# A change to a kernel

A Trainium2 kernel in raw Bass. Each change is traced through the code before it is run; then its result is given, and at the end why.

## The inputs

The reference program's inputs, by name, type and shape:

~~~text
x: float32 [2500, 256]
src: int32 [40000]
dst: int32 [40000]
edge_type_8: int32 [40000]
L0_gnn_W1: float32 [8, 256, 256]
L0_gnn_self_w1: float32 [256, 256]
L0_gnn_b1: float32 [256]
L0_gnn_W2: float32 [8, 256, 256]
L0_gnn_self_w2: float32 [256, 256]
L0_gnn_b2: float32 [256]
L0_ffn_gate_w: float32 [256, 8]
L0_ffn_gate_b: float32 [8]
L0_ffn_w1: float32 [8, 256, 1024]
L0_ffn_b1: float32 [8, 1024]
L0_ffn_w2: float32 [8, 1024, 256]
L0_ffn_b2: float32 [8, 256]
~~~

## The kernel

This version passes the check below. Parts that the changes do not touch are left out, as marked.

~~~python
from contextlib import ExitStack
import numpy as np
import concourse.bass as bass
from concourse import mybir
F32 = mybir.dt.float32
I32 = mybir.dt.int32
U32 = mybir.dt.uint32
ALU = mybir.AluOpType
ACT = mybir.ActivationFunctionType
AX = mybir.AxisListType
N, D, R, E = 2500, 256, 8, 40000
P = 125
NK = N // P
H = D // 128
TERMS = R + 1
CHUNKS = E // P
GROUP_CHUNKS = 16
GROUPS = CHUNKS // GROUP_CHUNKS
WIN = 16
KEYS = R * WIN
GROUP_WIN = 152
WINDOW_PASSES = -(-N // WIN)
NPAD = ((WINDOW_PASSES - 1) * WIN + GROUP_WIN + 127) // 128 * 128
EDGE_TILE, EDGE_TILES = 80, 4
RING = 16
HOTS = 8
OFFSETS = 8
SUMS = 4
STAGE = 8
STAGES = GROUP_CHUNKS // STAGE
SPAN = GROUP_WIN * R * H
SUMMED_CREDIT = RING + 1
ADDED_CREDIT = SUMMED_CREDIT + 1
W_STEPS = R * H * H
SELF_BLOCKS = 5
SELF_COLS = N // SELF_BLOCKS
EPS = 1e-5
EXPERTS, FF = 8, 1024
FT = FF // 128
CAP = -(-5 * N // (4 * EXPERTS))
SLOT_TILE, SLOT_TILES = 98, 4
SLOTS = SLOT_TILE * SLOT_TILES
assert RING == GROUP_CHUNKS and CAP <= SLOTS and GROUPS % 2 == 0 and RING % STAGE == 0 and GROUP_CHUNKS % RING == 0
B2_AT = EXPERTS * FT
GNN_AT = B2_AT + EXPERTS * H
BIASES = GNN_AT + 2 * H
NO_ROW = 8192
FLT_MAX = 3.4028234663852886e38
NAN_INF_TO = 10000.0
def w_steps_after(u):
    first, slots = 1, GROUP_CHUNKS - 3
    done = lambda v: min(W_STEPS, max(0, (v - first) * W_STEPS // slots))
    return range(done(u), done(u + 1))
def build(nc, io, out):
    with ExitStack() as ctx:
        def sb(name, shape, dt=F32):
            return ctx.enter_context(nc.sbuf_tensor(name, shape, dt))
        def sem(name):
            return ctx.enter_context(nc.semaphore(name))
        table = [nc.dram_tensor(f"table{l}", (N, D), F32, kind="Internal").ap() for l in range(2)]
        disp = nc.dram_tensor("dispatched", (EXPERTS * SLOTS, 2 * D), F32, kind="Internal").ap()
        slot_map = nc.dram_tensor("slot_map", (EXPERTS * SLOTS, 2), U32, kind="Internal").ap()
        rows = sb("rows", [P, NK, 2, D])
        f_rows, x_rows = rows[:, :, 0, :], rows[:, :, 1, :]
        cols = [sb(f"cols{i}", [128, H, NPAD]) for i in range(2)]
        accum = sb("accum", [128, 2 * SPAN])
        weights = [sb(f"weights{l}", [128, H, TERMS, D]) for l in range(2)]
        ring = sb("ring", [P, RING, D])
        hot = sb("hot", [P, HOTS, KEYS])
        ring_flat = ring[:, :, :].rearrange("p q d -> p (q d)")
        edges_i = ring_flat[:EDGE_TILE, 0:1500].bitcast(I32).rearrange("q (j t e) -> q j t e", j=3, t=EDGE_TILES)
        edges_f = ring_flat[:EDGE_TILE, 1500:3000].rearrange("q (j t e) -> q j t e", j=3, t=EDGE_TILES)
        edges_t = sb("edges_t", [P, 3, CHUNKS + GROUP_CHUNKS])
        spans = sb("spans", [EDGE_TILE, 2, EDGE_TILES])
        low, spread, place_in_group = (ring_flat[0:1, 3000 + i * CHUNKS:3000 + (i + 1) * CHUNKS] for i in range(3))
        first_start = sb("first_start", [1, CHUNKS])[:, :]
        flag = sb("flag", [1, 16])
        start_row = sb("start_row", [1, CHUNKS])
        off_f = sb("off_f", [1, CHUNKS])
        off_i = sb("off_i", [1, CHUNKS], I32)
        base_i = sb("base_i", [1, GROUPS], I32)
        passes_i = sb("passes_i", [1, 1], I32)
        key = sb("key", [P, CHUNKS + HOTS])
# ... lines 84 to 118 left out
        def slot_tiles(flat, at):
            return flat[:SLOT_TILE, at:at + SLOT_TILES * D].rearrange("p (j d) -> p j d", j=SLOT_TILES)
# ... lines 121 to 127 left out
        bank = [ctx.enter_context(nc.psum_tensor(f"bank{i}", [128, 512], F32)) for i in range(8)]
        chunk_sum = [bank[4 + i][:, 0:H * KEYS].rearrange("p (h k) -> p h k", h=H) for i in range(SUMS)]
        edges_in, gate_in, bias_in = sem("edges_in"), sem("gate_in"), sem("bias_in")
        x_in = [sem(f"x_in{i}") for i in range(4)]
        weights_in = [sem("weights_in0"), sem("weights_in1")]
        consts = sem("consts")
        dve_consts = sem("dve_consts")
# ... lines 135 to 146 left out
        L = []
        for l in range(2):
            s = lambda name: sem(f"{name}_{l}")
            L.append(dict(
                table_in=s("table_in"), rows_out=s("rows_out"), starts=s("starts"), starts_wide=s("starts_wide"),
                keyed=s("keyed"), staged=s("staged"), slot=[s(f"slot{q}") for q in range(RING)],
                hot=s("hot"), summed=s("summed"), added=s("added"), zeroed=s("zeroed"), w_done=s("w_done"),
                w_added=s("w_added"), self_done=s("self_done"), self_out=s("self_out"), cols_in=s("cols_in"),
                complete=s("complete"), relu=s("relu"), back=s("back"), back_a=s("back_a"), back_v=s("back_v"),
                claimed=s("claimed")))
        logits_done, scores_ready, exps_ready = sem("logits_done"), sem("scores_ready"), sem("exps_ready")
        totals_ready, before_ready = sem("totals_ready"), sem("before_ready")
        slots_ready, info_ready = sem("slots_ready"), sem("info_ready")
        pair = lambda name: [sem(f"{name}0"), sem(f"{name}1")]
        ew1_in, ew2_in, slot_rows_in, slot_res_in, info_in = map(
            pair, ("ew1_in", "ew2_in", "slot_rows_in", "slot_res_in", "info_in"))
        slots_turned, slot_cols_v, slot_cols_a = sem("slots_turned"), sem("slot_cols_v"), sem("slot_cols_a")
        mid_done, mid_a, mid_v = sem("mid_done"), sem("mid_a"), sem("mid_v")
        y_done, y_cols_in = sem("y_done"), sem("y_cols_in")
        y_turned, y_scaled, y_range, y_result, y_sent = (
            sem("y_turned"), sem("y_scaled"), sem("y_range"), sem("y_result"), pair("y_sent"))
        def passes_of(eng):
            eng.wait_ge(passes_ready, 1)
            return eng.value_load(passes_i[0:1, 0:1], min_val=1, max_val=WINDOW_PASSES)
        def strided_cols(buf, h, k0, nk):
            return buf[:, h, 0:N].rearrange("c (p k) -> c k p", k=NK)[:, k0:k0 + nk, :]
        block = ctx.enter_context(nc.Block())
        @block.sync
        def _(sp):
            x_v = io["x"].rearrange("(p k) d -> p k d", k=NK)
            for i in range(4):
                sp.dma_start(x_rows[:, 5 * i:5 * i + 5, :], x_v[:, 5 * i:5 * i + 5, :]).then_inc(x_in[i], 16)
            sp.dma_start(bias_rows[0:B2_AT, :], io["L0_ffn_b1"].rearrange("e (t c) -> (e t) c", c=128))\
              .then_inc(bias_in, 16)
            sp.dma_start(bias_rows[B2_AT:GNN_AT, :], io["L0_ffn_b2"].rearrange("e (h c) -> (e h) c", c=128))\
              .then_inc(bias_in, 16)
            for l in range(2):
                at = GNN_AT + H * l
                sp.dma_start(bias_rows[at:at + H, :], io[f"L0_gnn_b{l + 1}"].rearrange("(h c) -> h c", c=128))\
                  .then_inc(bias_in, 16)
            def load_weights(l):
                for h in range(H):
                    sp.dma_start(weights[l][:, h, 0:R, :],
                                 io[f"L0_gnn_W{l + 1}"][:, h * 128:h * 128 + 128, :].rearrange("r c o -> c r o"))\
                      .then_inc(weights_in[l], 16)
                    sp.dma_start(weights[l][:, h, R, :], io[f"L0_gnn_self_w{l + 1}"][h * 128:h * 128 + 128, :])\
                      .then_inc(weights_in[l], 16)
            t_v = table[0].rearrange("(p k) d -> p k d", k=NK)
            for i in range(5):
# ... lines 196 to 216 left out
            def load_w1(e, v):
                sp.dma_start(ew1[v], io["L0_ffn_w1"][bass.ds(e, 1), :, :].rearrange("a (h c) f -> c (a h) f", c=128))\
                  .then_inc(ew1_in[v], 16)
            def load_w2(e, v):
                sp.dma_start(ew2[v], io["L0_ffn_w2"][bass.ds(e, 1), :, :].rearrange("a (t c) d -> c (a t) d", c=128))\
                  .then_inc(ew2_in[v], 16)
            def slot_part(e, part):
                return disp[bass.ds(e * SLOTS, SLOTS), part * D:(part + 1) * D].rearrange(
                    "(p j) d -> p j d", j=SLOT_TILES)
            def load_info(e, v):
                sp.dma_start(slot_info[v][:, :, :], slot_map[bass.ds(e * SLOTS, SLOTS), :].rearrange(
                    "(p j) w -> p j w", j=SLOT_TILES)).then_inc(info_in[v], 16)
# ... lines 229 to 256 left out
        def _(pool):
# ... lines 258 to 275 left out
            def normalise(nth):
                pool.wait_ge(norm_ready, nth)
                for k in range(3, NK, 4):
                    pool.tensor_scalar(f_rows[:, k, :], x_rows[:, k, :], ln[:, 0, k:k + 1], ln[:, 4, k:k + 1],
                                       ALU.subtract, ALU.mult).then_inc(rows_ready_p, 1)
            normalise(1)
            for l in range(2):
                S = L[l]
                passes = passes_of(pool)
                with pool.Fori(0, passes) as k:
                    with pool.Fori(0, GROUPS) as g:
                        for u in range(GROUP_CHUNKS):
                            q = u % RING
                            if u % STAGE == 0:
                                pool.wait_ge(S["staged"], k * (GROUPS * STAGES) + g * STAGES + (u // STAGE + 1))
                                pool.wait_ge(S["summed"],
                                             k * CHUNKS + g * GROUP_CHUNKS + (u + STAGE + SUMMED_CREDIT - RING))
                                pool.sem_inc(S["claimed"], 1)
                                pool.wait_ge(S["table_in"], 5 * 16)
                            pool.indirect_dma_start(
                                ring[:, q, :], None, table[l],
                                bass.IndirectOffsetOnAxis(ap=stage[:, u // STAGE, u % STAGE:u % STAGE + 1], axis=0),
                            ).then_inc(S["slot"][q], 16)
            normalise(2)
            def to_slots(dest, source, done):
                for k in range(NK):
                    pool.indirect_dma_start(
                        dest, bass.IndirectOffsetOnAxis(ap=slot_to[:, k:k + 1], axis=0), source(k), None,
                        bounds_check=EXPERTS * SLOTS - 1, oob_is_err=False).then_inc(done, 16)
            pool.wait_ge(disp_zero, (2 * EXPERTS + 1) * 16)
            pool.wait_ge(slots_ready, 1)
# ... lines 307 to 309 left out
            for k in range(NK):
                pool.indirect_dma_start(
                    out, bass.IndirectOffsetOnAxis(ap=token_over[:, k:k + 1], axis=0), x_rows[:, k, :], None,
                    bounds_check=N - 1, oob_is_err=False).then_inc(over_out, 16)
            def send(half, v):
                e = half * 2 + v
# ... lines 316 to 323 left out
                for j in range(SLOT_TILES):
                    pool.indirect_dma_start(
                        out, bass.IndirectOffsetOnAxis(ap=slot_info[v][:, j, 0:1], axis=0), y_out[v][:, j, :], None,
                        bounds_check=N - 1, oob_is_err=False).then_inc(y_sent[v], 16)
            with pool.Fori(0, EXPERTS // 2) as half:
                for v in range(2):
# ... lines 330 to 334 left out
        def _(act):
            for j, name in enumerate(("dst", "edge_type_8", "src")):
                act.dma_start(edges_i[:, j, :, :],
                              io[name].rearrange("(t q e) -> q t e", q=EDGE_TILE, e=P)).then_inc(edges_in, 16)
            act.wait_ge(edges_in, 3 * 16)
            for j in range(3):
                nc.scalar.activation(edges_f[:, j], edges_i[:, j], ACT.Copy).then_inc(edges_as_f, 1)
            act.wait_ge(edges_turned, 3)
            nc.scalar.activation(edges_t[:, 0, 0:CHUNKS], bank[4][:P, 0:CHUNKS], ACT.Copy).then_inc(edges_copied, 1)
            nc.scalar.activation(edges_t[:, 1, 0:CHUNKS], bank[5][:P, 0:CHUNKS], ACT.Copy, scale=float(WIN), bias=1.0)\
                .then_inc(edges_copied, 1)
            nc.scalar.activation(edges_t[:, 2, CHUNKS:], bank[6][:P, 0:GROUP_CHUNKS], ACT.Copy)
            nc.scalar.activation(edges_t[:, 2, 0:CHUNKS], bank[6][:P, 0:CHUNKS], ACT.Copy).then_inc(edges_copied, 1)
            act.drain()
            def stage_indices(l, c, s):
                nc.scalar.activation(stage[:, s, :], edges_t[:, 2, bass.ds(c, STAGE)], ACT.Copy)\
                    .then_inc(L[l]["staged"], 1)
            def clear_accum(l, odd):
                nc.scalar.activation(
                    accum[:, bass.ds(odd * SPAN, SPAN)].rearrange("c (a b) -> c a b", b=GROUP_WIN),
                    zeros[:, None, 0:GROUP_WIN].to_broadcast([128, R * H, GROUP_WIN]), ACT.Copy)\
                    .then_inc(L[l]["zeroed"], 1)
            for s in range(STAGES):
                stage_indices(0, s * STAGE, s)
            act.wait_ge(consts, 1)
            clear_accum(0, 0)
            act.wait_ge(bias_turned, 1)
            nc.scalar.activation(bias_cols[:, :], bank[3][:, 0:BIASES], ACT.Copy)\
                .then_inc(bias_copied, 1)
            act.wait_ge(var_ready, 1)
            nc.scalar.activation(ln[:, 3, :], ln[:, 2, :], ACT.Sqrt).then_inc(std_ready, 1)
            def turned_out(first, count, per, dest):
                for i in range(count):
                    act.wait_ge(turned, first + i + 1)
                    nc.scalar.activation(dest(i), bank[4 + (first + i) % 4][:, 0:4 * per]
                                         .rearrange("c (k p) -> c k p", k=4), ACT.Copy).then_inc(turned_used, 1)
            def dest_cols(buf):
                return lambda i: strided_cols(buf, i % H, 4 * (i // H), 4)
            turned_out(0, 5 * H, P, dest_cols(cols[0]))
            for l in range(2):
                S = L[l]
                act.wait_ge(bias_copied, 1)
                at = GNN_AT + H * l
                for i in range(SELF_BLOCKS * H):
                    b, h = i // H, i % H
                    act.wait_ge(S["self_done"], i + 1)
                    nc.scalar.activation(cols[1 - l][:, h, b * SELF_COLS:(b + 1) * SELF_COLS],
                                         bank[4 + i % 4][:, 0:SELF_COLS], ACT.Identity,
                                         bias=bias_cols[:, at + h:at + h + 1]).then_inc(S["self_out"], 1)
                passes = passes_of(act)
                with act.Fori(0, passes) as k:
                    with act.Fori(0, GROUPS) as g:
                        for s in range(STAGES):
                            act.wait_ge(S["slot"][(s + 1) * STAGE - 1], k * (GROUPS * 16) + g * 16 + 16)
                            stage_indices(l, g * GROUP_CHUNKS + (GROUP_CHUNKS + s * STAGE), s)
                        act.wait_ge(S["w_done"], k * (GROUPS * H) + g * H + 2 * H)
                        clear_accum(l, (g + 1) % 2)
                if l == 0:
                    for i in range(0, NK // 2, 2):
                        act.wait_ge(S["back"], i + 1)
                        nc.scalar.activation(f_rows[:, 2 * i:2 * i + 2, :],
                                             bank[4 + i % 4][:P, :].rearrange("p (k d) -> p k d", k=2), ACT.Relu)\
                            .then_inc(S["back_a"], 1)
                    for s in range(STAGES):
                        stage_indices(1, s * STAGE, s)
                    clear_accum(1, 0)
                    act.wait_ge(S["back"], NK // 2)
                    nc.scalar.activation(cols[1][:, 1, 0:N], cols[1][:, 1, 0:N], ACT.Relu).then_inc(S["relu"], 1)
            act.drain().then_inc(clears_done, 1)
            act.wait_ge(var_ready, 2)
            nc.scalar.activation(ln[:, 3, :], ln[:, 2, :], ACT.Sqrt).then_inc(std_ready, 1)
            turned_out(5 * H, 5 * H, P, dest_cols(cols[1]))
            act.wait_ge(scores_ready, 1)
            nc.scalar.activation(lg[:, 1], lg[:, 0], ACT.Exp).then_inc(exps_ready, 1)
            def expert(half, v, first):
                e = half * 2 + v
                act.wait_ge(slots_turned, e * H + 2)
                nc.scalar.activation(slot_cols[v][:, 1, :], bank[5][:, 0:SLOTS], ACT.Copy).then_inc(slot_cols_a, 1)
                for t in range(0, FT, 2):
                    act.wait_ge(mid_done, e * FT + (t + 1))
                    nc.scalar.activation(hmid[v][:, t, :], bank[0][:, 0:SLOTS], ACT.Relu,
                                         bias=bias_cols[:, bass.ds(e * FT + t, 1)]).then_inc(mid_a, 1)
                if not first:
                    scale(half - (1 - v), 1 - v)
                for h in range(H):
                    act.wait_ge(y_done, e * H + (h + 1))
                    nc.scalar.activation(y_cols[v][:, h, :], bank[6 + h][:, 0:SLOTS], ACT.Identity,
                                         bias=bias_cols[:, bass.ds(B2_AT + e * H + h, 1)]).then_inc(y_cols_in, 1)
            def scale(half, v):
                e = half * 2 + v
                act.wait_ge(info_in[v], half * 16 + 16)
                for j in range(SLOT_TILES):
                    act.wait_ge(y_turned, e * 2 + (j // 2 + 1))
                    nc.scalar.activation(y_raw[v][:, j, :], bank[2 + j // 2][:SLOT_TILE, j % 2 * D:(j % 2 + 1) * D],
                                         ACT.Copy, scale=slot_info[v][:, j, 1:2].bitcast(F32)).then_inc(y_scaled, 1)
            expert(0, 0, True)
            expert(0, 1, False)
            with act.Fori(1, EXPERTS // 2) as half:
# ... lines 433 to 436 left out
        def _(pe):
            pe.wait_ge(consts, 1)
            for j in range(3):
                pe.wait_ge(edges_as_f, j + 1)
                for t in range(EDGE_TILES):
                    last = nc.tensor.transpose(bank[4 + j][:P, t * EDGE_TILE:(t + 1) * EDGE_TILE], edges_f[:, j, t, :],
                                               ident[0:EDGE_TILE, 0:EDGE_TILE])
                last.then_inc(edges_turned, 1)
            pe.wait_ge(spans_done, 1)
            for m in range(2):
                for t in range(EDGE_TILES):
                    last = nc.tensor.matmul(bank[m][0:1, t * EDGE_TILE:(t + 1) * EDGE_TILE], spans[:, m, t:t + 1],
                                            ident[0:EDGE_TILE, 0:EDGE_TILE], start=True, stop=True)
            last.then_inc(spans_turned, 1)
            pe.wait_ge(bias_in, 4 * 16)
            nc.tensor.transpose(bank[3][:, 0:BIASES], bias_rows[:, :], ident[0:BIASES, 0:BIASES])\
                .then_inc(bias_turned, 1)
            def turn_rows(first, rows, ready):
                for i in range(5 * H):
                    k0, h, n = 4 * (i // H), i % H, first + i
                    pe.wait_ge(rows_ready, ready * (NK // 4 * 3) + k0 // 4 * 3 + 3)
                    pe.wait_ge(rows_ready_p, ready * (NK // 4) + k0 // 4 + 1)
                    if i >= 4:
                        pe.wait_ge(turned_used, n - 3)
                    for j in range(4):
                        last = nc.tensor.transpose(bank[4 + n % 4][:, j * P:(j + 1) * P],
                                                   rows[:, k0 + j, h * 128:(h + 1) * 128], ident[0:P, 0:P])
                    last.then_inc(turned, 1)
            pe.wait_ge(edges_copied, 3)
            turn_rows(0, f_rows, 0)
            for l in range(2):
                S = L[l]
                pe.sem_inc(S["summed"], SUMMED_CREDIT)
                pe.sem_inc(S["w_done"], 2 * H)
                feats = cols[l]
                if l == 0:
                    pe.wait_ge(turned_used, 5 * H)
                else:
                    pe.wait_ge(L[0]["relu"], 2)
                    pe.wait_ge(L[0]["back_a"], 5)
                    pe.wait_ge(L[0]["back_v"], 5)
                pe.wait_ge(weights_in[l], 2 * H * 16)
                for i in range(SELF_BLOCKS * H):
                    b, ho = i // H, i % H
                    if i >= 4:
                        pe.wait_ge(S["self_out"], i - 3)
                    for h in range(H):
                        last = nc.tensor.matmul(bank[4 + i % 4][:, 0:SELF_COLS],
                                                weights[l][:, h, R, ho * 128:(ho + 1) * 128],
                                                feats[:, h, b * SELF_COLS:(b + 1) * SELF_COLS],
                                                start=(h == 0), stop=(h == H - 1))
                    last.then_inc(S["self_done"], 1)
                pe.wait_ge(S["self_out"], SELF_BLOCKS * H)
                def weight_step(k, g, w):
                    ho, r, h = w // (R * H), w % (R * H) // H, w % H
                    if w == 0:
                        pe.wait_ge(S["added"], k * CHUNKS + g * GROUP_CHUNKS + ADDED_CREDIT)
                    if r == h == 0:
                        pe.wait_ge(S["w_added"], k * (GROUPS * H) + (g - 1) * H + (ho + 1))
                    at = ((g - 1) % 2) * SPAN + (h * R + r) * GROUP_WIN
                    ins = nc.tensor.matmul(bank[2 + ho][:, 0:GROUP_WIN], weights[l][:, h, r, ho * 128:(ho + 1) * 128],
                                           accum[:, bass.ds(at, GROUP_WIN)],
                                           start=(r == h == 0), stop=(w % (R * H) == R * H - 1))
                    if w % (R * H) == R * H - 1:
                        ins.then_inc(S["w_done"], 1)
                def group(k, g, first=False):
                    chunks = pe.snap(k * CHUNKS + g * GROUP_CHUNKS)
                    hots = pe.snap(k * (CHUNKS + HOTS) + g * GROUP_CHUNKS)
                    gathers = pe.snap(k * (GROUPS * 16) + g * 16)
                    for u in range(GROUP_CHUNKS):
                        q = u % RING
                        pe.wait_ge(S["slot"][q], gathers + 16)
                        pe.wait_ge(S["hot"], hots + (u + 1))
                        pe.wait_ge(S["added"], chunks + (u + ADDED_CREDIT - SUMS + 1))
                        for h in range(H):
                            last = nc.tensor.matmul(chunk_sum[u % SUMS][:, h, :], ring[:, q, h * 128:(h + 1) * 128],
                                                    hot[:, u % HOTS, :], start=True, stop=True)
                        last.then_inc(S["summed"], 1)
                        if not first:
                            for w in w_steps_after(u):
                                weight_step(k, g, w)
                passes = passes_of(pe)
                with pe.Fori(0, passes) as k:
                    pe.wait_ge(S["starts"], k + 1)
                    nc.tensor.matmul(bank[0][:P, 0:CHUNKS], ones[0:1, 0:P], start_row[0:1, :], start=True, stop=True)\
                        .then_inc(S["starts_wide"], 1)
                    group(k, 0, first=True)
                    with pe.Fori(1, GROUPS) as g:
                        group(k, g)
                    for w in range(W_STEPS):
                        weight_step(k, GROUPS, w)
                res = cols[1 - l]
                pe.wait_ge(S["complete"], 1)
                for i in range(NK // 2):
                    if i >= 4:
                        if l == 0 and i % 2 == 0:
                            pe.wait_ge(S["back_a"], (i - 4) // 2 + 1)
                        elif l == 0:
                            pe.wait_ge(S["back_v"], (i - 4) // 2 + 1)
                        else:
                            pe.wait_ge(S["back_v"], i - 3)
                    for j in range(4):
                        k0, h = 2 * i + j // H, j % H
                        last = nc.tensor.transpose(bank[4 + i % 4][:P, j * 128:(j + 1) * 128],
                                                   strided_cols(res, h, k0, 1)[:, 0, :], ident[:, :])
                    last.then_inc(S["back"], 1)
            pe.wait_ge(L[1]["back_v"], NK // 2)
            turn_rows(5 * H, f_rows, 1)
            pe.wait_ge(turned_used, 2 * 5 * H)
            pe.wait_ge(gate_in, 2 * 16)
            for k in range(NK):
                for h in range(H):
                    last = nc.tensor.matmul(bank[2][:P, k * EXPERTS:(k + 1) * EXPERTS],
                                            strided_cols(cols[1], h, k, 1)[:, 0, :], gate_w[:, h, :],
                                            start=(h == 0), stop=(h == H - 1))
            last.then_inc(logits_done, 1)
            pe.wait_ge(totals_ready, 1)
            nc.tensor.matmul(bank[3][:P, 0:EXPERTS], tri[:, :], counts[:, :, NK - 1], start=True, stop=True)\
                .then_inc(before_ready, 1)
            def turn_slots(half, v):
                e = half * 2 + v
                pe.wait_ge(slot_rows_in[v], half * 16 + 16)
                for h in range(H):
                    pe.wait_ge(slot_cols_a if h else slot_cols_v, e + 1)
                    for j in range(SLOT_TILES):
                        last = nc.tensor.transpose(bank[4 + h][:, j * SLOT_TILE:(j + 1) * SLOT_TILE],
                                                   slot_rows[v][:, j, h * 128:(h + 1) * 128],
                                                   ident[0:SLOT_TILE, 0:SLOT_TILE])
                    last.then_inc(slots_turned, 1)
            def turn_back(half, v):
                e = half * 2 + v
                pe.wait_ge(y_cols_in, e * H + H)
                if not (isinstance(e, int) and e == 0):
                    pe.wait_ge(y_scaled, e * SLOT_TILES)
                for j in range(SLOT_TILES):
                    for h in range(H):
                        at = j % 2 * D + h * 128
                        last = nc.tensor.transpose(bank[2 + j // 2][:SLOT_TILE, at:at + 128],
                                                   y_cols[v][:, h, j * SLOT_TILE:(j + 1) * SLOT_TILE], ident[:, :])
                    if j % 2:
                        last.then_inc(y_turned, 1)
            def expert(half, v, first=False, last_one=False):
                e = half * 2 + v
                pe.wait_ge(slot_cols_v, e + 2)
                pe.wait_ge(slot_cols_a, e + 2)
                pe.wait_ge(ew1_in[v], half * 16 + 16)
                for t in range(FT):
                    pe.wait_ge(mid_v if t % 2 else mid_a, e * (FT // 2) + (t // 2 + 1))
                    for h in range(H):
                        last = nc.tensor.matmul(bank[t % 2][:, 0:SLOTS], ew1[v][:, h, t * 128:(t + 1) * 128],
                                                slot_cols[v][:, h, :], start=(h == 0), stop=(h == H - 1))
                    last.then_inc(mid_done, 1)
                if not first:
                    turn_back(half - (1 - v), 1 - v)
# ... lines 591 to 595 left out
                for ho in range(H):
                    if not first:
                        pe.wait_ge(y_cols_in, e * H)
                    for t in range(FT):
                        last = nc.tensor.matmul(bank[6 + ho][:, 0:SLOTS], ew2[v][:, t, ho * 128:(ho + 1) * 128],
                                                hmid[v][:, t, :], start=(t == 0), stop=(t == FT - 1))
                    last.then_inc(y_done, 1)
            turn_slots(0, 0)
            expert(0, 0, first=True)
# ... lines 605 to 612 left out
        def _(dve):
            V = nc.vector
# ... lines 615 to 621 left out
            def layer_norm(nth, arrived):
# ... lines 623 to 646 left out
                for k in range(NK):
                    if k % 4 != 3:
                        V.tensor_scalar(f_rows[:, k, :], x_rows[:, k, :], ln[:, 0, k:k + 1], ln[:, 4, k:k + 1],
                                        ALU.subtract, ALU.mult).then_inc(rows_ready, 1)
            layer_norm(1, lambda k: dve.wait_ge(x_in[k // 5], 16))
            dve.wait_ge(spans_turned, 1)
            V.tensor_copy(low, bank[0][0:1, 0:CHUNKS])
            def by_group(v):
                return v.rearrange("a (g c) -> a g c", c=GROUP_CHUNKS)
            def of_first(v):
                return by_group(v)[:, :, 0:1].to_broadcast([1, GROUPS, GROUP_CHUNKS])
# ... lines 658 to 679 left out
            for l in range(2):
                S = L[l]
# ... lines 682 to 685 left out
                def windows(k):
                    dve.drain()
                    V.tensor_scalar(start_row[:, :], first_start, moved, None, ALU.add).then_inc(S["starts"], 1)
                    dve.drain()
                    V.tensor_tensor(moved, moved, step, ALU.add)
                    V.tensor_tensor(by_group(off_f[:, :]), by_group(start_row[:, :]), of_first(start_row[:, :]),
                                    ALU.subtract)
                    V.tensor_copy(base_i[:, :], by_group(start_row[:, :])[:, :, 0])
                    dve.drain()
                    V.tensor_copy(off_i[:, :], off_f[:, :])
                    dve.wait_ge(edges_copied, 3)
                    dve.wait_ge(S["starts_wide"], k + 1)
                    V.tensor_tensor(key_t[:, 0, :], edges_t[:, 0, 0:CHUNKS], bank[0][:P, 0:CHUNKS], ALU.subtract)
                    dve.drain()
                    V.tensor_tensor(key_t[:, 1, :], key_t[:, 0, :], edges_t[:, 1, 0:CHUNKS], ALU.add)
                    V.tensor_scalar(key_t[:, 2, :], key_t[:, 0, :], 0.0, None, ALU.is_ge)
                    dve.drain()
                    V.scalar_tensor_tensor(key_t[:, 2, :], key_t[:, 0, :], float(WIN), key_t[:, 2, :],
                                           ALU.is_lt, ALU.mult)
                    dve.drain()
                    V.tensor_tensor(key_t[:, 1, :], key_t[:, 1, :], key_t[:, 2, :], ALU.mult)
                    dve.drain()
                    V.tensor_scalar(key[:, 0:CHUNKS], key_t[:, 1, :], -1.0, None, ALU.add)
                    dve.drain()
                def one_hot(c, u):
                    V.tensor_scalar(hot[:, u % HOTS, :], key_iota[:, :], key[:, bass.ds(c, 1)],
                                    None, ALU.is_equal).then_inc(S["hot"], 1)
                def add_chunk(chunks, buf, off, u):
                    at = accum[:, bass.ds(buf, SPAN)].rearrange("c (h r n) -> c h r n", h=H, r=R)\
                        [:, :, :, bass.ds(off, WIN)]
                    dve.wait_ge(S["summed"], chunks + (u + SUMMED_CREDIT + 1))
                    dve.wait_ge(S["added"], chunks + (u + ADDED_CREDIT))
                    V.tensor_tensor(at, chunk_sum[u % SUMS].rearrange("c h (r n) -> c h r n", r=R), at, ALU.add)\
                        .then_inc(S["added"], 1)
                def add_weighted(k, g, ho):
                    base = dve.value_load(base_i[0:1, bass.ds(g - 1, 1)], min_val=0, max_val=NPAD - GROUP_WIN)
                    at = res[:, ho, bass.ds(base, GROUP_WIN)]
                    dve.wait_ge(S["w_done"], k * (GROUPS * H) + g * H + (ho + 3))
                    dve.wait_ge(S["w_added"], k * (GROUPS * H) + g * H + ho)
                    V.tensor_tensor(at, bank[2 + ho][:, 0:GROUP_WIN], at, ALU.add).then_inc(S["w_added"], 1)
                def group(k, g, first=False):
                    chunks = dve.snap(k * CHUNKS + g * GROUP_CHUNKS)
                    column = dve.snap(g * GROUP_CHUNKS)
                    buf = dve.snap((g % 2) * SPAN)
                    for u in range(GROUP_CHUNKS):
                        if u % OFFSETS == 0:
                            dve.load(off_regs, off_i[0:1, bass.ds(column + u, OFFSETS)])
                            offs = [dve.snap(r, min_val=0, max_val=GROUP_WIN - WIN) for r in off_regs]
                        if u == 0:
                            dve.wait_ge(S["zeroed"], k * GROUPS + g + 1)
                        add_chunk(chunks, buf, offs[u % OFFSETS], u)
                        one_hot(column + (u + HOTS), u)
                        if not first and u in (GROUP_CHUNKS // 2 + 1, GROUP_CHUNKS - 1):
                            add_weighted(k, g, int(u == GROUP_CHUNKS - 1))
                passes = passes_of(dve)
                dve.wait_ge(S["self_out"], SELF_BLOCKS * H)
                with dve.Fori(0, passes) as k:
                    windows(k)
                    for u in range(HOTS):
                        one_hot(u, u)
                    group(k, 0, first=True)
                    with dve.Fori(1, GROUPS) as g:
                        group(k, g)
                    for ho in range(H):
                        add_weighted(k, GROUPS, ho)
                dve.drain().then_inc(S["complete"], 1)
                if l == 0:
                    for i in range(1, NK // 2, 2):
                        dve.wait_ge(S["back"], i + 1)
                        V.tensor_scalar(f_rows[:, 2 * i:2 * i + 2, :],
                                        bank[4 + i % 4][:P, :].rearrange("p (k d) -> p k d", k=2), 0.0, None, ALU.max)\
                            .then_inc(S["back_v"], 1)
                    dve.wait_ge(S["back"], NK // 2)
                    V.tensor_scalar(res[:, 0, 0:N], res[:, 0, 0:N], 0.0, None, ALU.max).then_inc(S["relu"], 1)
                else:
                    for i in range(NK // 2):
                        dve.wait_ge(S["back"], i + 1)
                        V.tensor_tensor(x_rows[:, 2 * i:2 * i + 2, :], x_rows[:, 2 * i:2 * i + 2, :],
                                        bank[4 + i % 4][:P, :].rearrange("p (k d) -> p k d", k=2), ALU.add)\
                            .then_inc(S["back_v"], 1)
            layer_norm(2, lambda k: dve.wait_ge(L[1]["back_v"], k // 2 + 1))
            wide = [P, NK, EXPERTS]
            dve.wait_ge(logits_done, 1)
            dve.wait_ge(gate_in, 2 * 16)
            V.tensor_tensor(lg[:, 0], bank[2][:P, 0:NK * EXPERTS].rearrange("p (k e) -> p k e", k=NK),
                            gate_b[:, None, :].to_broadcast(wide), ALU.add)
            dve.drain()
            V.tensor_reduce(tok[:, 0, :], lg[:, 0], AX.X, ALU.max)
            dve.drain()
            V.tensor_tensor(lg[:, 0], lg[:, 0], tok[:, 0, :, None].to_broadcast(wide), ALU.subtract)\
                .then_inc(scores_ready, 1)
            dve.wait_ge(exps_ready, 1)
# ... lines 778 to 780 left out
            dve.drain()
            V.tensor_tensor(lg[:, 2], lg[:, 1], tok[:, 2, :, None].to_broadcast(wide), ALU.mult)
            dve.drain()
            best = tok[:, 3, :]
            V.tensor_reduce(best, lg[:, 2], AX.X, ALU.max)
            dve.drain()
            V.tensor_tensor(lg[:, 3], lg[:, 2], tok[:, 3, :, None].to_broadcast(wide), ALU.is_equal)
            dve.drain()
            V.scalar_tensor_tensor(lg[:, 0], e_iota[:, None, :].to_broadcast(wide), float(-EXPERTS), lg[:, 3],
                                   ALU.add, ALU.mult)
            dve.drain()
# ... lines 792 to 800 left out
            for e in range(EXPERTS):
                last = V.tensor_tensor_scan(counts[:, e, :], picked[:, e, :], zeros[:P, 0:NK], 0.0, ALU.add, ALU.add)
            last.then_inc(totals_ready, 1)
            dve.wait_ge(before_ready, 1)
            place = lg[:, 1].rearrange("p k e -> p (k e)").rearrange("p (e k) -> p e k", e=EXPERTS)
# ... lines 806 to 832 left out
            def result(half, v):
# ... lines 834 to 844 left out
                V.tensor_tensor(y_out[v], y_out[v], slot_res[v], ALU.add).then_inc(y_result, 1)
            def expert(half, v, first):
                e = half * 2 + v
                dve.wait_ge(slots_turned, e * H + 1)
                V.tensor_copy(slot_cols[v][:, 0, :], bank[4][:, 0:SLOTS]).then_inc(slot_cols_v, 1)
                for t in range(1, FT, 2):
                    dve.wait_ge(mid_done, e * FT + (t + 1))
                    V.tensor_scalar(hmid[v][:, t, :], bank[1][:, 0:SLOTS],
                                    bias_cols[:, bass.ds(e * FT + t, 1)], 0.0, ALU.add, ALU.max).then_inc(mid_v, 1)
                if not first:
                    result(half - (1 - v), 1 - v)
# ... lines 856 to 863 left out
INPUTS = ["x", "src", "dst", "edge_type_8", "L0_gnn_W1", "L0_gnn_self_w1", "L0_gnn_b1", "L0_gnn_W2",
          "L0_gnn_self_w2", "L0_gnn_b2", "L0_ffn_gate_w", "L0_ffn_gate_b", "L0_ffn_w1", "L0_ffn_b1",
          "L0_ffn_w2", "L0_ffn_b2"]
SHAPES = {"x": (N, D), "src": (E,), "dst": (E,), "edge_type_8": (E,),
# ... lines 868 to 871 left out
def declare(nc):
    io = {n: nc.dram_tensor(f"in_{n}", SHAPES[n], I32 if n in ("src", "dst", "edge_type_8") else F32,
                            kind="ExternalInput").ap() for n in INPUTS}
    build(nc, io, nc.dram_tensor("out", (N, D), F32, kind="ExternalOutput").ap())
def kernel(**inputs):
    import concourse.bacc as bacc
    from concourse.bass_utils import run_bass_kernel_spmd
    nc = bacc.Bacc("TRN2", target_bir_lowering=False, num_devices=1)
    declare(nc)
    arrays = {f"in_{n}": np.ascontiguousarray(inputs[n]) for n in INPUTS}
    return run_bass_kernel_spmd(nc, [arrays], core_ids=[0]).results[0]["out"]
~~~

## The check

Each version is built for the chip and then run in the instruction-level simulator with its race detector on. The run must end, and the outputs must be finite and agree with the reference within bounds. A version can fail by a data race, a semaphore race, a deadlock, NaN or inf, wrong values, a read of memory that it has not written, or a refusal by the build. The simulator fills memory that was never written with NaN and refuses most reads of bytes that still belong to an earlier tile. The race detector takes semaphore waits and drains, with what follows from them, as order. Queue order serves between TensorE's matmuls and transposes, except in the row-tile case below; on another engine it does not order a compute instruction's write after an earlier compute instruction's read, whatever the distance. It also counts as data races, when nothing orders them, two engines on one PSUM bank and 32-partition quadrant, reads included; two matmuls from different row tiles of one tiling mode into one bank and quadrant; and two Pool instructions in which different Q7 cores both read or both write the same 16 partitions, the cores being counted from each operand's start partition. A wait on an engine's compute instruction covers its earlier compute instructions. Most reads of SBUF or PSUM bytes last written under another tensor's name are refused, padding included.

## Change 1, to the kernel above

~~~diff
--- before.py
+++ after.py
@@ -34,12 +34,14 @@
 W_STEPS = R * H * H
 SELF_BLOCKS = 5
 SELF_COLS = N // SELF_BLOCKS
+SELF_AT = 4
 EPS = 1e-5
 EXPERTS, FF = 8, 1024
 FT = FF // 128
 CAP = -(-5 * N // (4 * EXPERTS))
 SLOT_TILE, SLOT_TILES = 98, 4
 SLOTS = SLOT_TILE * SLOT_TILES
+assert SELF_AT + SELF_BLOCKS * H <= GROUP_CHUNKS
 assert RING == GROUP_CHUNKS and CAP <= SLOTS and GROUPS % 2 == 0 and RING % STAGE == 0 and GROUP_CHUNKS % RING == 0
 B2_AT = EXPERTS * FT
 GNN_AT = B2_AT + EXPERTS * H
@@ -165,6 +167,8 @@
         y_done, y_cols_in = sem("y_done"), sem("y_cols_in")
         y_turned, y_scaled, y_range, y_result, y_sent = (
             sem("y_turned"), sem("y_scaled"), sem("y_range"), sem("y_result"), pair("y_sent"))
+        def in_register(eng, value):
+            return value if isinstance(value, int) else eng.snap(value)
         def passes_of(eng):
             eng.wait_ge(passes_ready, 1)
             return eng.value_load(passes_i[0:1, 0:1], min_val=1, max_val=WINDOW_PASSES)
@@ -373,22 +377,27 @@
             turned_out(0, 5 * H, P, dest_cols(cols[0]))
             for l in range(2):
                 S = L[l]
+                def ahead(k, g):
+                    for s in range(STAGES):
+                        act.wait_ge(S["slot"][(s + 1) * STAGE - 1], k * (GROUPS * 16) + g * 16 + 16)
+                        stage_indices(l, g * GROUP_CHUNKS + (GROUP_CHUNKS + s * STAGE), s)
+                    act.wait_ge(S["w_done"], k * (GROUPS * H) + g * H + 2 * H)
+                    clear_accum(l, (g + 1) % 2)
+                passes = passes_of(act)
+                ahead(0, 0)
                 act.wait_ge(bias_copied, 1)
                 at = GNN_AT + H * l
                 for i in range(SELF_BLOCKS * H):
                     b, h = i // H, i % H
                     act.wait_ge(S["self_done"], i + 1)
                     nc.scalar.activation(cols[1 - l][:, h, b * SELF_COLS:(b + 1) * SELF_COLS],
-                                         bank[4 + i % 4][:, 0:SELF_COLS], ACT.Identity,
+                                         bank[2 + i % 2][:, 0:SELF_COLS], ACT.Identity,
                                          bias=bias_cols[:, at + h:at + h + 1]).then_inc(S["self_out"], 1)
-                passes = passes_of(act)
-                with act.Fori(0, passes) as k:
+                with act.Fori(1, GROUPS) as g:
+                    ahead(0, g)
+                with act.Fori(1, passes) as k:
                     with act.Fori(0, GROUPS) as g:
-                        for s in range(STAGES):
-                            act.wait_ge(S["slot"][(s + 1) * STAGE - 1], k * (GROUPS * 16) + g * 16 + 16)
-                            stage_indices(l, g * GROUP_CHUNKS + (GROUP_CHUNKS + s * STAGE), s)
-                        act.wait_ge(S["w_done"], k * (GROUPS * H) + g * H + 2 * H)
-                        clear_accum(l, (g + 1) % 2)
+                        ahead(k, g)
                 if l == 0:
                     for i in range(0, NK // 2, 2):
                         act.wait_ge(S["back"], i + 1)
@@ -475,18 +484,16 @@
                     pe.wait_ge(L[0]["relu"], 2)
                     pe.wait_ge(L[0]["back_a"], 5)
                     pe.wait_ge(L[0]["back_v"], 5)
-                pe.wait_ge(weights_in[l], 2 * H * 16)
-                for i in range(SELF_BLOCKS * H):
+                def self_step(i):
                     b, ho = i // H, i % H
-                    if i >= 4:
-                        pe.wait_ge(S["self_out"], i - 3)
+                    if i >= 2:
+                        pe.wait_ge(S["self_out"], i - 1)
                     for h in range(H):
-                        last = nc.tensor.matmul(bank[4 + i % 4][:, 0:SELF_COLS],
+                        last = nc.tensor.matmul(bank[2 + i % 2][:, 0:SELF_COLS],
                                                 weights[l][:, h, R, ho * 128:(ho + 1) * 128],
                                                 feats[:, h, b * SELF_COLS:(b + 1) * SELF_COLS],
                                                 start=(h == 0), stop=(h == H - 1))
                     last.then_inc(S["self_done"], 1)
-                pe.wait_ge(S["self_out"], SELF_BLOCKS * H)
                 def weight_step(k, g, w):
                     ho, r, h = w // (R * H), w % (R * H) // H, w % H
                     if w == 0:
@@ -499,10 +506,10 @@
                                            start=(r == h == 0), stop=(w % (R * H) == R * H - 1))
                     if w % (R * H) == R * H - 1:
                         ins.then_inc(S["w_done"], 1)
-                def group(k, g, first=False):
-                    chunks = pe.snap(k * CHUNKS + g * GROUP_CHUNKS)
-                    hots = pe.snap(k * (CHUNKS + HOTS) + g * GROUP_CHUNKS)
-                    gathers = pe.snap(k * (GROUPS * 16) + g * 16)
+                def group(k, g, between=lambda u: None):
+                    chunks = in_register(pe, k * CHUNKS + g * GROUP_CHUNKS)
+                    hots = in_register(pe, k * (CHUNKS + HOTS) + g * GROUP_CHUNKS)
+                    gathers = in_register(pe, k * (GROUPS * 16) + g * 16)
                     for u in range(GROUP_CHUNKS):
                         q = u % RING
                         pe.wait_ge(S["slot"][q], gathers + 16)
@@ -512,19 +519,30 @@
                             last = nc.tensor.matmul(chunk_sum[u % SUMS][:, h, :], ring[:, q, h * 128:(h + 1) * 128],
                                                     hot[:, u % HOTS, :], start=True, stop=True)
                         last.then_inc(S["summed"], 1)
-                        if not first:
-                            for w in w_steps_after(u):
-                                weight_step(k, g, w)
-                passes = passes_of(pe)
-                with pe.Fori(0, passes) as k:
+                        between(u)
+                def self_steps(u):
+                    if u == SELF_AT:
+                        pe.wait_ge(weights_in[l], 2 * H * 16)
+                    if SELF_AT <= u < SELF_AT + SELF_BLOCKS * H:
+                        self_step(u - SELF_AT)
+                def one_pass(k, between=lambda u: None):
                     pe.wait_ge(S["starts"], k + 1)
                     nc.tensor.matmul(bank[0][:P, 0:CHUNKS], ones[0:1, 0:P], start_row[0:1, :], start=True, stop=True)\
                         .then_inc(S["starts_wide"], 1)
-                    group(k, 0, first=True)
+                    group(k, 0, between)
+                    if isinstance(k, int):
+                        pe.wait_ge(S["self_out"], SELF_BLOCKS * H)
                     with pe.Fori(1, GROUPS) as g:
-                        group(k, g)
+                        def weight_steps(u):
+                            for w in w_steps_after(u):
+                                weight_step(k, g, w)
+                        group(k, g, weight_steps)
                     for w in range(W_STEPS):
                         weight_step(k, GROUPS, w)
+                passes = passes_of(pe)
+                one_pass(0, self_steps)
+                with pe.Fori(1, passes) as k:
+                    one_pass(k)
                 res = cols[1 - l]
                 pe.wait_ge(S["complete"], 1)
                 for i in range(NK // 2):
@@ -724,9 +742,9 @@
                     dve.wait_ge(S["w_added"], k * (GROUPS * H) + g * H + ho)
                     V.tensor_tensor(at, bank[2 + ho][:, 0:GROUP_WIN], at, ALU.add).then_inc(S["w_added"], 1)
                 def group(k, g, first=False):
-                    chunks = dve.snap(k * CHUNKS + g * GROUP_CHUNKS)
-                    column = dve.snap(g * GROUP_CHUNKS)
-                    buf = dve.snap((g % 2) * SPAN)
+                    chunks = in_register(dve, k * CHUNKS + g * GROUP_CHUNKS)
+                    column = in_register(dve, g * GROUP_CHUNKS)
+                    buf = in_register(dve, (g % 2) * SPAN)
                     for u in range(GROUP_CHUNKS):
                         if u % OFFSETS == 0:
                             dve.load(off_regs, off_i[0:1, bass.ds(column + u, OFFSETS)])
@@ -738,16 +756,20 @@
                         if not first and u in (GROUP_CHUNKS // 2 + 1, GROUP_CHUNKS - 1):
                             add_weighted(k, g, int(u == GROUP_CHUNKS - 1))
                 passes = passes_of(dve)
-                dve.wait_ge(S["self_out"], SELF_BLOCKS * H)
-                with dve.Fori(0, passes) as k:
+                def one_pass(k):
                     windows(k)
                     for u in range(HOTS):
                         one_hot(u, u)
                     group(k, 0, first=True)
+                    if isinstance(k, int):
+                        dve.wait_ge(S["self_out"], SELF_BLOCKS * H)
                     with dve.Fori(1, GROUPS) as g:
                         group(k, g)
                     for ho in range(H):
                         add_weighted(k, GROUPS, ho)
+                one_pass(0)
+                with dve.Fori(1, passes) as k:
+                    one_pass(k)
                 dve.drain().then_inc(S["complete"], 1)
                 if l == 0:
                     for i in range(1, NK // 2, 2):
~~~

### Trace

1. Hunks in order.
 - Constants: `SELF_AT = 4`, with an assert that 4 + 10 <= 16.
 - `in_register`: a snap only for non-ints.
 - ACT: `ahead(k, g)` holds the old loop body. `ahead(0, 0)` now runs before the ten self evacuations, which read `bank[2 + i % 2]`. The loops become g = 1..19 of pass 0, then k from 1.
 - PE: `self_step` uses banks 2 and 3 with wait `i - 1`. The `weights_in` and `self_out` waits move into pass 0. `group` takes `between`, and pass 0 is peeled.
 - DVE: snaps go through `in_register`, the `self_out` wait moves after group 0, and pass 0 is peeled.

2. Constants: NK = 20, H = 2, CHUNKS = 320, GROUPS = 20, STAGES = 2, W_STEPS = 32, credits 17 and 18. `self_steps` fires at u = 4..13, so i = 0..9: all ten steps, none lost.

3. Does ACT stall for ever in `ahead(0, 0)`? It waits for slots 7 and 15 at 16, `w_done` at 4. Pool group 0 needs `staged` 1 and 2, which ACT issued earlier for each layer. It needs `summed` 9 and 17, covered by `pe.sem_inc(S["summed"], SUMMED_CREDIT)`. It also needs `table_in` 80. For layer 1 the table comes from `f_rows`, whose relu halves ACT and DVE make before this point. SP's waits are left out, and no printed line makes them depend on self steps. `w_done` 4 is the PE credit, issued at the top of the layer. So the wait ends without any self step.

4. Does PE stall? Chunks 0..3 need slots, `hot` 1..4 and `added` 15..18 (credits). Chunk 4 needs `added` 19, the first DVE add, which needs `zeroed` 1, `summed` 18 and DVE's windows; none of these needs `self_out`. At u = 4 and 5, i = 0 and 1 have no `self_out` wait. At u = 6, i = 2 waits for 1; at u = 13, i = 9 waits for 8. ACT gives these after `ahead(0, 0)`, which step 3 releases. PE's wait for 10 and DVE's wait for 10 then close. No cycle.

5. Group 1: Pool needs `staged` 3 and 4 (from `ahead(0, 0)`) and `summed` 25 and 33 (8 and 16 real sums); group 0 supplies them. DVE needs `zeroed` 2, also from `ahead(0, 0)`. PE's weight step 0 waits for `added` 34, 16 real adds. ACT `ahead(0, 1)` waits for `w_done` 6, met when group 1's two halves finish. Middle g = 10: `w_done` 24 = 4 + 20. Last g = 19: 42. Pass 1, g = 0: 44, after the tail `weight_step(k, GROUPS, w)`. All counts match the old ones.

6. Are banks 2 and 3 free for the first self step? In layer 0 bank 3 held the transposed biases. ACT read them before `turned_out`, and PE waits for `turned_used` 10, a later ACT instruction. In layer 1 their last reader is DVE's `add_weighted`; `pe.wait_ge(L[0]["relu"], 2)` takes in DVE's later relu. Inside the sequence i = 2 rewrites bank 2 after `self_out` 1 (i = 0 evacuated), and i = 3 rewrites bank 3 after 2. The one-bank rule of the Trainium skill (PSUM, bank × quadrant) holds. 500 fp32 fit the 512 of a bank.

7. Weight steps on banks 2 and 3 start in group 1, after `pe.wait_ge(S["self_out"], SELF_BLOCKS * H)`. Their `w_added` waits at g = 1 are 1 and 2. DVE's own wait in `add_weighted` at g = 1 is 2, so a credit of 2 is implied in left-out lines. At g = 2 the wait for 3 covers the first real read.

8. Does a chunk matmul clear a self sum's bits? The Trainium skill (PSUM) confines a `first_mm` clear to its own bank and quadrants. Chunk sums sit in banks 4..7, and each self step issues both its h matmuls together.

9. Banks 4..7 for chunks 0..3 in layer 0: the last readers are `turned_out`, waited for. In layer 1 they are the `back` evacuations, closed by `back_a` 5 and `back_v` 5. The removed PE wait guarded only the old self banks.

10. The early clear of accum half 1. In layer 1 its last reader is PE's tail of layer 0, `((20 - 1) % 2) * SPAN`. The PE credit is a bare `sem_inc`, and by the Trainium skill (PSUM, engine vs sequencer instructions) it does not by itself prove completion. ACT, however, has already passed `act.wait_ge(S["back"], NK // 2)` on later PE work, which covers PE reads; PE's `complete` wait covers the DVE writes. In layer 0 no printed line touches half 1 earlier.

11. DVE now runs windows and group 0 before `self_out`. It writes `start_row`, `key`, `hot` and accum half 0. Layer 0's PE reads of `hot` and `start_row` precede `back`, already waited for. `res` is first touched by `add_weighted` at g = 1, after the moved wait for 10, so ACT's writes to `cols[1 - l]` are ordered. The allocation of `key_t` is left out and rests on no printed line.

12. Weights: `pe.wait_ge(weights_in[l], 2 * H * 16)` at u = 4 precedes both the self and weight reads. `feats` is ready through the layer-top waits. ACT's overwrite of `cols[0]` in layer 1 follows `self_done`, hence all layer 0 reads.

13. Do int k and g build? `0 * CHUNKS + g * GROUP_CHUNKS` is int plus register expression, a form already used in `B2_AT + e * H + h`. With both ints, `chunks + ...` is a plain number, and `bass.ds(0, SPAN)` is static. `windows(0)` waits for 1. Closures `ahead`, `self_steps` and `weight_steps` are called within their own iteration of l, and each helper's `last` is local.

14. Is `Fori(1, passes)` safe with passes = 1? `passes_of` has `min_val=1`, so zero trips can occur, where the old loop always had one. All three engines use the same bounds, while Pool keeps `Fori(0, passes)`: totals match if the loop tests its bound before entry. The Trainium skill does not say how this loop is lowered. This stays a residual risk. With passes = 2, k = 1 continues `hots` at 328, `chunks` at 320 and `gathers` at 320, consistent with pass 0.

15. Weighing: no printed line gives a race, cycle or wrong operand. The riskiest new access is the first self matmul into banks 2 and 3 while DVE or ACT may still read them; the layer-top waits and `self_out >= i - 1` close it. The later `res` access is closed by the moved DVE wait. What remains is the zero-trip loop and left-out aliases. The forecast is a pass.

Verdict before the run: it passes the check (chance of passing: 85 in 100).

### Result

The version deadlocked.

~~~text
DeadlockException: Deadlock detected!
simulate(): machine quiescent with 5 timeline(s) still parked — deadlock:
  The program has branches, so an instruction said to be still to come may never run.
  Core 0: PE is stuck at I-7179 (FusedRegOps, just before kernel.py:519): slot0_0 (Sem137) is 320 and must be >= 336. Everything found on this core that adds to it has run; PL I-279 (DMACopy, kernel.py:299) is the last in program order.
  Core 0: ACT is stuck at I-7124 (FusedRegOps, just before kernel.py:354): slot7_0 (Sem144) is 320 and must be >= 336. Everything found on this core that adds to it has run; PL I-300 (DMACopy, kernel.py:299) is the last in program order.
  Core 0: DVE is stuck at I-4751 (EventSemaphore, just before kernel.py:736): summed_0 (Sem154) is 337 and must be >= 338. PE I-1839 (Matmult, kernel.py:519) would add 1, but comes 3 instructions after I-7179, where PE is stuck; 31 more instructions would add to it.
  Core 0: PL is stuck at I-7114 (FusedRegOps, just before kernel.py:299): staged_1 (Sem173) is 0 and must be >= 1. ACT I-879 (Activation, kernel.py:354) would add 1, but comes 16 instructions after I-7124, where ACT is stuck; 7 more instructions would add to it.
  Core 0: SP is stuck at I-104 (EventSemaphore, just before kernel.py:220): back_a_0 (Sem165) is 0 and must be >= 1. ACT I-870 (Activation, kernel.py:404) would add 1, but comes 11 instructions after I-7124, where ACT is stuck; 4 more instructions would add to it.
~~~

## Trying a fix

Step 14's zero-trip loop is the fault: with `passes` 1, `Fori(1, passes)` still ran k = 1. PE and ACT want slots at 320 + 16 = 336, DVE `summed` 338; Pool sits in layer 1. Every loop must start at 0; only self steps tolerate repetition, so evacuations precede ACT's loop.

~~~diff
--- before.py
+++ after.py
@@ -385,5 +385,4 @@
                     clear_accum(l, (g + 1) % 2)
                 passes = passes_of(act)
-                ahead(0, 0)
                 act.wait_ge(bias_copied, 1)
                 at = GNN_AT + H * l
@@ -394,7 +393,5 @@
                                          bank[2 + i % 2][:, 0:SELF_COLS], ACT.Identity,
                                          bias=bias_cols[:, at + h:at + h + 1]).then_inc(S["self_out"], 1)
-                with act.Fori(1, GROUPS) as g:
-                    ahead(0, g)
-                with act.Fori(1, passes) as k:
+                with act.Fori(0, passes) as k:
                     with act.Fori(0, GROUPS) as g:
                         ahead(k, g)
@@ -531,6 +528,5 @@
                         .then_inc(S["starts_wide"], 1)
                     group(k, 0, between)
-                    if isinstance(k, int):
-                        pe.wait_ge(S["self_out"], SELF_BLOCKS * H)
+                    pe.wait_ge(S["self_out"], SELF_BLOCKS * H)
                     with pe.Fori(1, GROUPS) as g:
                         def weight_steps(u):
@@ -541,7 +537,6 @@
                         weight_step(k, GROUPS, w)
                 passes = passes_of(pe)
-                one_pass(0, self_steps)
-                with pe.Fori(1, passes) as k:
-                    one_pass(k)
+                with pe.Fori(0, passes) as k:
+                    one_pass(k, self_steps)
                 res = cols[1 - l]
                 pe.wait_ge(S["complete"], 1)
@@ -762,12 +757,10 @@
                         one_hot(u, u)
                     group(k, 0, first=True)
-                    if isinstance(k, int):
-                        dve.wait_ge(S["self_out"], SELF_BLOCKS * H)
+                    dve.wait_ge(S["self_out"], SELF_BLOCKS * H)
                     with dve.Fori(1, GROUPS) as g:
                         group(k, g)
                     for ho in range(H):
                         add_weighted(k, GROUPS, ho)
-                one_pass(0)
-                with dve.Fori(1, passes) as k:
+                with dve.Fori(0, passes) as k:
                     one_pass(k)
                 dve.drain().then_inc(S["complete"], 1)
~~~

All engines now count passes as Pool does. ACT's evacuations need only PE's group 0, whose indices and cleared accum half were issued earlier, so no cycle forms. A later pass repeats the self matmuls into banks 2 and 3 after `starts`, which follows DVE's reads; ACT evacuates only the first ten. The waits repeat harmlessly. The remaining risk is a second fault, hidden in layer 1 or in a left-out alias. A pass is likely. Chance of passing: 87 in 100.

The patched version passed the check.

The run bears out the count and clears the deadlock; no chip ran it. The failing run's counts show one pass, so a run on that input does not reach the repeated self matmuls; they stay unproven, as does each hunk alone. The patch cures the fault but gives up `ahead(0, 0)` before the evacuations and repeats self matmuls in any later pass. "Every loop must start at 0" is false: `Fori(1, GROUPS)` makes 19 trips. No other printed loop needs mending.

## Why change 1 failed

The deciding rule follows from the counts in the message: `Fori` with bounds that are equal only at run time still runs its body once, because the end is not tested before entry. Before the change the pass loops started at 0 and `passes_of` has `min_val=1`, so none relied on such a test. The extra trip is in the built program and no instruction can supply the missing increments, so a chip executing it would hang too (not run).

The trace in hindsight. Step 14 found the place and left it open. It read `min_val=1`, said that zero trips can occur (false: the bounds can be equal, but the body then still runs once), and wrote that totals match "if the loop tests its bound before entry". That condition was never settled, yet step 15 forecast a pass on it.

Taking the other case by hand would have shown the stop: with one pass, `Fori(0, passes)` on Pool gathers once into slot 0 for each of 20 groups, and an unwanted k = 1 on PE asks for one gather more.

Step 7 is incomplete. At g = 1, DVE's `w_added` waits are 2 for ho = 0 and 3 for ho = 1, the second met by the first real add. For layer 0, steps 3 to 5 trace pass 0 of the failing version correctly: its run got through that pass, and never reached the self steps of layer 1, where step 3 rests in part on SP's left-out lines. The patched version passed, but it moves ACT's evacuations before `ahead(0, 0)`, so its run does not test the order of step 3 in layer 1.

To carry over. When the first trip of a run-time loop is peeled, work the smallest permitted count through every engine, including the engine whose loop was not peeled. Treat a possible zero-trip `Fori` as running once unless a branch guards it.
